# A change to a kernel

A Trainium2 kernel in Tile for eight cores. Each change is traced through the code before it is run; then its result is given, and at the end why.

## The inputs

From the reference program:

~~~python
kernel_name = 'mk_adaln_d1_jaxref_r8_f3fc06'
~~~

The reference program's inputs, by name, type and shape, before any split over the cores:

~~~text
L0_attn_x: bfloat16 [8, 512, 128]
L0_attn_norm_w: bfloat16 [128]
L0_attn_W_v: bfloat16 [128, 128]
L0_attn_W_a: bfloat16 [2176, 128]
L0_attn_W_out: bfloat16 [128, 128]
L0_ffn_router_weight: bfloat16 [8, 128]
L0_ffn_router_bias: bfloat16 [8]
L0_ffn_gate_up_proj: bfloat16 [8, 512, 128]
L0_ffn_gate_up_proj_bias: bfloat16 [8, 512]
L0_ffn_down_proj: bfloat16 [8, 128, 256]
L0_ffn_down_proj_bias: bfloat16 [8, 128]
L0_c: bfloat16 [8, 128]
L0_wmod: bfloat16 [128, 768]
~~~

## The kernel

This version passes the check below.

~~~python
from concourse import mybir
import concourse.bass as bass
BF = mybir.dt.bfloat16
F16 = mybir.dt.float16
F32 = mybir.dt.float32
U32 = mybir.dt.uint32
A = mybir.ActivationFunctionType
OP = mybir.AluOpType
AX = mybir.AxisListType
T, D, H, M, E, I = 512, 128, 8, 16, 8, 256
TB = 128
NB = T // TB
NBD = 3
L = 16
C = TB // L
TP = TB // 2
ALL = ("core_a", "core_b", "hbm")
DELTA = 4
def input_shard_spec():
    return {"L0_attn_x": (ALL, None, None), "L0_c": (ALL, None)}
def kernel(tc, ins, outs):
    nc = tc.nc
    out = outs[0]
    x_d, c_d, wmod_d = ins["L0_attn_x"], ins["L0_c"], ins["L0_wmod"]
    nw_d, wv_d, wa_d, wo_d = ins["L0_attn_norm_w"], ins["L0_attn_W_v"], ins["L0_attn_W_a"], ins["L0_attn_W_out"]
    rw_d, rb_d = ins["L0_ffn_router_weight"], ins["L0_ffn_router_bias"]
    gu_d, gub_d = ins["L0_ffn_gate_up_proj"], ins["L0_ffn_gate_up_proj_bias"]
    dn_d, dnb_d = ins["L0_ffn_down_proj"], ins["L0_ffn_down_proj_bias"]
    V, S, G, P, SY = nc.vector, nc.scalar, nc.gpsimd, nc.tensor, nc.sync
    with tc.tile_pool(name="cst", bufs=1) as cp, tc.tile_pool(name="wk", bufs=2) as wk, \
            tc.tile_pool(name="big", bufs=2, space=bass.MemoryType.PSUM) as pbig, \
            tc.tile_pool(name="scan", bufs=3, space=bass.MemoryType.PSUM) as pscan, \
            tc.tile_pool(name="misc", bufs=1, space=bass.MemoryType.PSUM) as pmisc:
        S.preload_act_table_set("natural_log_exp_and_others")
        cT = cp.tile([128, 1], BF, name="cT")
        SY.dma_start(cT[:], c_d[:, :].rearrange("o d -> d o"))
        wmod = cp.tile([128, 768], BF, name="wmod")
        S.dma_start(wmod[:], wmod_d[:, :])
        xs = cp.tile([128, NB, D], BF, name="xs")
        SY.dma_start(xs[:], x_d[0].rearrange("(k p) d -> p k d", p=128))
        waT = cp.tile([128, H * M * (M + 1)], BF, name="waT")
        SY.dma_start(waT[:], wa_d[:, :], transpose=True)
        nw = cp.tile([128, 1], BF, name="nw")
        G.dma_start(nw[:], nw_d[:].rearrange("(d o) -> d o", o=1))
        wvT = cp.tile([128, 128], BF, name="wvT")
        SY.dma_start(wvT[:], wv_d[:, :], transpose=True)
        woT = cp.tile([128, 128], BF, name="woT")
        SY.dma_start(woT[:], wo_d[:, :], transpose=True)
        guT = cp.tile([128, E, 512], BF, name="guT")
        for q in range(4):
            SY.dma_start(guT[:, 2 * q:2 * q + 2, :].rearrange("p e o -> p (e o)"),
                         gu_d[2 * q:2 * q + 2].rearrange("e o d -> (e o) d"), transpose=True)
        dnT = cp.tile([128, 2, E, 128], BF, name="dnT")
        for q in range(2):
            SY.dma_start_transpose(dnT[:, q].rearrange("p e d -> p (e d)"),
                                   dn_d[:, :, q * 128:(q + 1) * 128].rearrange("e d i -> (e d) i"))
        ones = cp.tile([128, 128], BF, name="ones")
        V.memset(ones[:], 1.0)
        cm5 = cp.tile([128, 8], F32, name="cm5")
        V.memset(cm5[:], -0.5)
        istk = cp.tile([128, 18], BF, name="istk")
        V.memset(istk[:], 0.0)
        mones = cp.tile([128, 1], BF, name="mones")
        V.memset(mones[:], -1.0)
        BD = [cp.tile([128, TP, 128, 2], BF, name=f"BD{b}") for b in range(NBD)]
        def bdz(b, q, n=1024):
            return BD[b][:].rearrange("p a c t -> p (a c t)").bitcast(U32)[:, q * n:(q + 1) * n]
        V.memset(bdz(0, 0), 0)
        for q in range(1, 4):
            V.tensor_copy(bdz(0, q), bdz(0, 0))
        ident = cp.tile([128, 128], BF, name="ident")
        G.affine_select(ident[:], ones[:], [[-1, 128]], OP.is_equal, 0.0, base=0, channel_multiplier=1)
        bo0 = cp.tile([128, 8, 16], BF, name="bo0")
        G.affine_select(bo0[:], ones[:].rearrange("p (h i) -> p h i", h=8), [[-16, 8], [0, 16]], OP.is_ge, 0.0, base=0, channel_multiplier=1)
        bo = cp.tile([128, 8, 16], BF, name="bo")
        G.affine_select(bo[:], bo0[:], [[16, 8], [0, 16]], OP.is_ge, 0.0, base=15, channel_multiplier=-1)
        bof = bo[:].rearrange("p h i -> p (h i)")
        negsel = cp.tile([128, 16, 128], BF, name="negsel")
        G.affine_select(negsel[:].rearrange("p i (h j) -> p i h j", h=8), mones[:, 0:1].unsqueeze(2).unsqueeze(3).to_broadcast([128, 16, 8, 16]),
                        [[-1, 16], [-16, 8], [0, 16]], OP.is_equal, 0.0, base=0, channel_multiplier=1)
        sumsel = cp.tile([128, 144], BF, name="sumsel")
        rw = cp.tile([E, 128], BF, name="rw")
        G.dma_start(rw[:], rw_d[:, :])
        rbp = cp.tile([128, E], BF, name="rbp")
        gub = cp.tile([128, E, 128], BF, name="gub")
        dnb = cp.tile([128, 128], BF, name="dnb")
        sel4 = cp.tile([128, 4, TB], BF, name="sel4")
        def late_consts():
            G.memset(sumsel[:], 0)
            G.affine_select(sumsel[:, 15:143].rearrange("p (h i) -> p h i", h=8), bo[:], [[0, 8], [1, 16]], OP.is_equal, 0.0, base=0, channel_multiplier=0)
            for q in range(8):
                G.memset(bdz(1, q), 0)
            G.affine_select(sel4[:], ones[:, 0:1].unsqueeze(2).to_broadcast([128, 4, TB]), [[-1, 4], [0, TB]], OP.is_equal, 0.0, base=0, channel_multiplier=1)
            for t in (rbp, dnb):
                G.memset(t[:], 0)
            G.memset(gub[:].rearrange("p e o -> p (e o)").bitcast(U32), 0)
            G.dma_start(rbp[0:1, :], rb_d[:].rearrange("(o e) -> o e", o=1))
            G.dma_start(gub[0:4], gub_d[:, :].rearrange("e (q p) -> q e p", q=4))
            G.dma_start(dnb[0:E, :], dnb_d[:, :])
            for b in range(2, NBD):
                for q in range(8):
                    G.memset(bdz(b, q), 0)
        sc = cp.tile([128, 4], F32, name="sc")
        S.activation(sc[:, 0:1], cT[:], A.Exp, scale=-1.0)
        V.tensor_scalar(sc[:, 1:2], sc[:, 0:1], 1.0, None, op0=OP.add)
        V.reciprocal(sc[:, 2:3], sc[:, 1:2])
        V.tensor_tensor(sc[:, 3:4], sc[:, 2:3], cT[:], op=OP.mult)
        s3 = cp.tile([128, 2], BF, name="s3")
        V.tensor_copy(s3[:, 0:1], sc[:, 3:4])
        V.tensor_tensor(s3[:, 1:2], sc[:, 3:4], s3[:, 0:1], op=OP.subtract)
        sB3 = cp.tile([128, 2, 128], BF, name="sB3")
        V.tensor_copy(sB3[:], s3[:].unsqueeze(2).to_broadcast([128, 2, 128]))
        pm = pbig.tile([128, 1024], F32, name="pm", tag="big")
        for o, n in ((0, 256), (256, 128), (512, 128)):
            wo = {0: 0, 256: 256, 512: 640}[o]
            for k in range(2):
                P.matmul(pm[:, o:o + n], sB3[:, k, :], wmod[:, wo:wo + n], start=(k == 0), stop=(k == 1))
        mod = cp.tile([128, 4, 128], BF, name="mod")
        V.tensor_scalar(mod[:, 1, :], pm[:, 128:256], 1.0, None, op0=OP.add)
        S.copy(mod[:, 0, :], pm[:, 0:128])
        pT = pmisc.tile([128, 2], F32, name="pT", tag="misc")
        for q in range(2):
            for k in range(2):
                P.matmul(pT[:, q:q + 1], wmod[:, (3 + q) * 128:(4 + q) * 128], s3[:, k:k + 1], start=(k == 0), stop=(k == 1))
        gab = cp.tile([128, 2, 128], F32, name="gab")
        mT = cp.tile([128, 2], F32, name="mT")
        S.copy(gab[:, 0], pm[:, 256:384])
        S.copy(gab[:, 1], pm[:, 512:640])
        S.copy(mT[:], pT[:])
        def stats(xap, nk):
            mv = wk.tile([128, nk, 2], F32, name=f"mv{nk}")
            for k in range(nk):
                st = wk.tile([128, 6], F32, name="st", bufs=4)
                V.bn_stats(st[:], xap[:, k, :])
                V.bn_aggr(mv[:, k, :], st[:])
            ve = wk.tile([128, nk], F32, name=f"ve{nk}")
            V.tensor_scalar(ve[:], mv[:, :, 1], 1e-5, None, op0=OP.add)
            return mv, ve
        xg = cp.tile([128, NB, D], F32, name="xg")
        hnT = cp.tile([128, T], BF, name="hnT")
        mv, ve = stats(xs[:], NB)
        rs = cp.tile([128, 2, NB], F32, name="rs")
        S.activation(rs[:, 0], ve[:], A.Ln)
        S.activation(rs[:, 1], rs[:, 0], A.Exp, scale=-0.5)
        h = cp.tile([128, NB, D], BF, name="h")
        ssq = cp.tile([128, NB], F32, name="ssq")
        rr = cp.tile([128, 3, NB], F32, name="rr")
        nwf = cp.tile([128, 1], F32, name="nwf")
        for k in range(NB):
            V.tensor_scalar(h[:, k, :], xs[:, k, :], mv[:, k, 0:1], rs[:, 1, k:k + 1], op0=OP.subtract, op1=OP.mult)
        for k in range(NB):
            V.tensor_tensor(h[:, k], h[:, k], mod[:, 1, :], op=OP.mult)
            V.tensor_tensor(h[:, k], h[:, k], mod[:, 0, :], op=OP.add)
            sq = wk.tile([128, D], BF, name="sq", bufs=1)
            S.activation(sq[:], h[:, k, :], A.Square, accum_out=ssq[:, k:k + 1])
            V.tensor_scalar(rr[:, 0, k:k + 1], ssq[:, k:k + 1], 1.0 / D, 1e-5, op0=OP.mult, op1=OP.add)
            S.activation(rr[:, 1, k:k + 1], rr[:, 0, k:k + 1], A.Ln)
            S.activation(rr[:, 2, k:k + 1], rr[:, 1, k:k + 1], A.Exp, scale=-0.5)
        V.tensor_copy(nwf[:], nw[:])
        for k in range(NB):
            hn = wk.tile([128, D], BF, name="hn")
            V.tensor_scalar(hn[:], h[:, k, :], rr[:, 2, k:k + 1], None, op0=OP.mult)
            pt = pscan.tile([128, D], BF, name="pt", tag="ps")
            P.transpose(pt[:], hn[:], ident[:])
            V.tensor_scalar(hnT[:, k * 128:(k + 1) * 128], pt[:], nwf[:], None, op0=OP.mult)
        for q in range(4, 8):
            S.copy(bdz(0, q), bdz(0, 0))
        waTm = waT[:].rearrange("d (h i m) -> d i h m", h=H, i=M)
        waR = cp.tile([128, M, H, 16], BF, name="waR")
        for q in range(4):
            (V.tensor_copy if q % 2 == 0 else S.copy)(waR[:, 4 * q:4 * q + 4], waTm[:, 4 * q:4 * q + 4, :, 1:17])
        nident = cp.tile([128, 128], BF, name="nident")
        V.tensor_scalar(nident[:], ident[:], -1.0, None, op0=OP.mult)
        late_consts()
        def late_setup():
            with nc.allow_low_precision(reason="0/1 values"):
                V.tensor_reduce(istk[:, 0:16], ident[:].rearrange("p (h i) -> p i h", h=8), axis=AX.X, op=OP.add)
            gt = cp.tile([128, 2, 128], F32, name="gt")
            for k in range(2):
                V.tensor_scalar(gt[:, k], gab[:, k], 0.0, 2.0, op0=OP.is_ge, op1=OP.mult)
                V.tensor_scalar(gt[:, k], gt[:, k], -1.0, None, op0=OP.add)
                V.tensor_tensor(gab[:, k], gt[:, k], gab[:, k], op=OP.mult)
                V.scalar_tensor_tensor(mod[:, 2 + k, :], gab[:, k], 0.25, gt[:, k], op0=OP.max, op1=OP.mult)
            modT = cp.tile([128, 2], F32, name="modT")
            V.tensor_copy(modT[:, 0:1], mT[:, 0:1])
            V.tensor_scalar(modT[:, 1:2], mT[:, 1:2], 1.0, None, op0=OP.add)
            woTg = cp.tile([128, 128], BF, name="woTg")
            V.tensor_tensor(woTg[:], woT[:], mod[:, 2, :], op=OP.mult)
            prw = pmisc.tile([128, E], BF, name="prw", tag="misc")
            P.transpose(prw[:], rw[:], ident[0:E, 0:E])
            rwT = cp.tile([128, E], BF, name="rwT")
            V.tensor_copy(rwT[:], prw[:])
            G.tensor_tensor(xg[:], h[:], mod[:, 2:3, :].to_broadcast([128, NB, D]), op=OP.mult)
            G.tensor_tensor(xg[:], xg[:], xs[:], op=OP.add)
            wtp = cp.tile([128, 128], BF, name="wtp")
            G.memset(wtp[:], 0)
            return modT, woTg, rwT, wtp
        ebv, av, stv, bpv, ssv = {}, {}, {}, {}, {}
        def phase_a(b):
            hb = hnT[:, b * TB:(b + 1) * TB]
            mxs = []
            for g in range(2):
                pl = pbig.tile([128, 8, TB], F32, name="pl", tag="big")
                for m in range(8):
                    P.matmul(pl[:, m, :], waT[:, 8 * g + m::17], hb, start=True, stop=True)
                mx = wk.tile([128, TB], BF, name=f"mx{g}")
                V.tensor_reduce(mx[:], pl[:].rearrange("p m t -> p t m"), axis=AX.X, op=OP.max)
                mxs.append(mx)
            p16 = pmisc.tile([128, 2, TB], F32, name="p16", tag="misc")
            P.matmul(p16[:, 0, :], waT[:, 16::17], hb, start=True, stop=True)
            mxa = wk.tile([128, TB], BF, name="mxa")
            V.tensor_tensor(mxa[:], mxs[0][:], mxs[1][:], op=OP.max)
            mxf = wk.tile([128, TB], BF, name="mxf")
            V.tensor_tensor(mxf[:], p16[:, 0, :], mxa[:], op=OP.max)
            Eb = wk.tile([128, TP, M, 2], BF, name="Eb")
            for g in range(2):
                pe = pbig.tile([128, 8, TP, 2], F32, name="pe", tag="big")
                for q in range(8):
                    i = 8 * g + q
                    pq = pe[:, q].rearrange("p a t -> p (a t)")
                    P.matmul(pq, waR[:, i].rearrange("d h j -> d (h j)"), hb, start=True, stop=False)
                    P.matmul(pq, negsel[:, i, :], mxf[:], start=False, stop=True)
                S.activation(Eb[:, :, 8 * g:8 * g + 8, :], pe[:].rearrange("p q a t -> p a q t"), A.Exp)
            pv = pmisc.tile([128, 2, TB], F32, name="pv", tag="misc")
            P.matmul(pv[:, 0, :], waT[:, 0::17], hb, start=True, stop=False)
            P.matmul(pv[:, 0, :], nident[:], mxf[:], start=False, stop=True)
            P.matmul(pv[:, 1, :], wvT[:], hb, start=True, stop=True)
            e0 = wk.tile([128, TB], BF, name="e0")
            S.activation(e0[:], pv[:, 0, :], A.Exp)
            wvb = wk.tile([128, TB], BF, name="wvb", bufs=NB)
            V.tensor_tensor(wvb[:], pv[:, 1, :], e0[:], op=OP.mult)
            psm = pmisc.tile([128, TB], F32, name="psm", tag="misc")
            for i in range(M):
                P.matmul(psm[:], sumsel[:, 15 - i:143 - i], Eb[:, :, i, :], start=(i == 0), stop=False)
            P.matmul(psm[:], ident[:], e0[:], start=False, stop=True)
            r = wk.tile([128, C, L], F32, name="r", bufs=NB)
            ls = wk.tile([128, TB], F32, name="ls")
            S.activation(ls[:], psm[:], A.Ln)
            S.activation(r[:].rearrange("p c l -> p (c l)"), ls[:], A.Exp, scale=-1.0)
            ebv[b] = Eb
            av[b] = (r, wvb)
        def scatter(b):
            Eb = ebv[b]
            for hh in range(H):
                SY.dma_start(BD[b % NBD][16 * hh:16 * hh + 16, :, 16 * hh:16 * hh + 16, :], Eb[16 * hh:16 * hh + 16])
        def bdw(b, t):
            return BD[b % NBD][:, t // 2, :, t % 2]
        def scan_step(b, l):
            if l == 0:
                stv[b] = wk.tile([128, C, L, 18], BF, name="St", bufs=NB)
            St, (r, wvb) = stv[b], av[b]
            wvl = wvb[:].rearrange("p (c l) -> p c l", c=C)
            ps = pscan.tile([128, C, 17], F32, name="ps")
            for c in range(C):
                rhs = istk[:, 0:17] if l == 0 else St[:, c, l - 1, 0:17]
                P.matmul(ps[:, c, :], bdw(b, c * L + l), rhs, start=(c == 0), stop=False)
            P.matmul(ps[:, :, 16], ident[:], wvl[:, :, l], start=False, stop=True)
            V.tensor_tensor(St[:, :, l, 0:17], ps[:], r[:, :, l:l + 1].to_broadcast([128, C, 17]), op=OP.mult)
        def maps(b):
            St = stv[b]
            BS = wk.tile([128, C, 8, 16], BF, name="BS", bufs=1)
            for q in range(0, C, 4):
                V.tensor_tensor(BS[:, q:q + 4], St[:, q:q + 4, L - 2, 0:16].unsqueeze(2).to_broadcast([128, 4, 8, 16]), bo[:].unsqueeze(1).to_broadcast([128, 4, 8, 16]), op=OP.mult)
            pb = pbig.tile([128, C, 128], F32, name="pb", tag="big")
            for c in range(C):
                P.matmul(pb[:, c, :], BS[:, c].rearrange("p h j -> p (h j)"), bdw(b, c * L + L - 1), start=True, stop=True)
            BP = wk.tile([128, C, 128], BF, name="BP", bufs=1)
            S.copy(BP[:], pb[:])
            bpv[b] = BP
        def tail(b):
            St, (r, wvb), BP = stv[b], av[b], bpv[b]
            ss = wk.tile([128, C + 1], BF, name="ss", bufs=3)
            ssv[b] = ss
            if b == 0:
                V.memset(ss[:, 0:1], 0.0)
            else:
                V.tensor_copy(ss[:, 0:1], ssv[b - 1][:, C:C + 1])
            pr = wk.tile([128, C, L, 16], BF, name="pr", bufs=1)
            sB = wk.tile([128, C, 16], BF, name="sB")
            HC = C // 2
            for c in range(C):
                pc = pscan.tile([128, 1], F32, name="pc", tag="ps")
                P.matmul(pc[:], BP[:, c, :], ss[:, c:c + 1], start=True, stop=True)
                V.scalar_tensor_tensor(ss[:, c + 1:c + 2], pc[:], r[:, c, L - 1:L], St[:, c, L - 1, 16:17], op0=OP.mult, op1=OP.add)
                if c % 2 == 1:
                    yield
                if c % HC == HC - 2:
                    lo = c + 2 - HC
                    sd = wk.tile([128, HC, 16], BF, name="sd")
                    V.tensor_tensor(sd[:], istk[:, 0:16].unsqueeze(1).to_broadcast([128, HC, 16]), ss[:, lo:lo + HC].unsqueeze(2).to_broadcast([128, HC, 16]), op=OP.mult)
                    psb = pscan.tile([128, HC, 16], F32, name="psb", tag="ps")
                    P.matmul(psb[:], bof, sd[:], start=True, stop=True)
                    S.copy(sB[:, lo:lo + HC], psb[:])
                    (V if lo else G).tensor_tensor(pr[:, lo:lo + HC], St[:, lo:lo + HC, :, 0:16], sB[:, lo:lo + HC].unsqueeze(2).to_broadcast([128, HC, L, 16]), op=OP.mult)
            yield
            po = pmisc.tile([128, D], F32, name="po", tag="misc")
            P.matmul(po[:], St[:, :, :, 16].rearrange("p c l -> p (c l)"), woTg[:], start=True, stop=False)
            for j in range(16):
                P.matmul(po[:], pr[:, :, :, j].rearrange("p c l -> p (c l)"), woTg[:], start=False, stop=(j == 15))
            x1 = wk.tile([128, D], F32, name="x1", bufs=4)
            V.tensor_tensor(x1[:], po[:], xg[:, b, :], op=OP.add)
            yield
            mv, ve = stats(x1[:].unsqueeze(1), 1)
            rs = wk.tile([128, 1], F32, name="rs1")
            G.tensor_tensor(rs[:], ve[:], cm5[:, 0:1], op=OP.pow)
            z2 = wk.tile([128, D], BF, name="z2", bufs=1)
            V.tensor_scalar(z2[:], x1[:], mv[:, 0, 0:1], rs[:], op0=OP.subtract, op1=OP.mult)
            pt2 = pmisc.tile([128, D], BF, name="pt2", tag="misc")
            P.transpose(pt2[:], z2[:], ident[:])
            h2 = wk.tile([128, TB], BF, name="h2", bufs=3)
            V.tensor_scalar(h2[:], pt2[:], modT[:, 1:2], modT[:, 0:1], op0=OP.mult, op1=OP.add)
            yield
            plr = pmisc.tile([128, E], F32, name="plr", tag="misc")
            P.matmul(plr[:], h2[:], rwT[:], start=True, stop=False)
            P.matmul(plr[:], ones[:], rbp[:], start=False, stop=True)
            lg = wk.tile([128, E], F32, name="lg")
            V.tensor_copy(lg[:], plr[:])
            t8 = wk.tile([128, 8], F32, name="t8")
            V.max(t8[:], lg[:])
            ld = wk.tile([128, E], F32, name="ld")
            V.tensor_scalar(ld[:], lg[:], t8[:, 0:1], None, op0=OP.subtract)
            th = wk.tile([128, E], F32, name="th")
            S.activation(th[:], ld[:], A.Tanh, scale=0.5)
            dv = wk.tile([128, E], F32, name="dv")
            V.tensor_scalar(dv[:], th[:], -1.0, 1.0, op0=OP.mult, op1=OP.add)
            V.reciprocal(dv[:], dv[:])
            ee = wk.tile([128, E], F32, name="ee")
            V.scalar_tensor_tensor(ee[:], th[:], 1.0, dv[:], op0=OP.add, op1=OP.mult)
            em = wk.tile([128, E], F32, name="em")
            es = wk.tile([128, 1], F32, name="es")
            V.scalar_tensor_tensor(em[:], lg[:], t8[:, 3:4], ee[:], op0=OP.is_ge, op1=OP.mult, accum_out=es[:])
            er = wk.tile([128, 1], F32, name="er")
            V.reciprocal(er[:], es[:])
            V.tensor_scalar(wtp[:, 0:E], em[:], er[:], None, op0=OP.mult)
            yield
            pw = pbig.tile([128, E, TB], F32, name="pw", tag="big")
            for e in range(E):
                P.matmul(pw[:, e, :], wtp[:, e:e + 1].to_broadcast([128, 128]), ident[:], start=True, stop=True)
            wB = wk.tile([128, E, TB], BF, name="wB", bufs=2)
            S.copy(wB[:], pw[:])
            pwt = pmisc.tile([128, 128], BF, name="pwt", tag="misc")
            P.transpose(pwt[:], wtp[:], ident[:])
            wT = wk.tile([128, 128], BF, name="wT", bufs=3)
            V.tensor_copy(wT[:], pwt[:])
            yield
            act = wk.tile([128, E, 2, TB], BF, name="act", bufs=2)
            for ep in range(E // 2):
                pg = pbig.tile([128, 2, 4, TB], F32, name="pg", tag="big")
                for ei in range(2):
                    e = 2 * ep + ei
                    P.matmul(pg[:, ei].rearrange("p q t -> p (q t)"), gub[:, e, :], sel4[:].rearrange("p q t -> p (q t)"), start=True, stop=False)
                    for q in range(4):
                        P.matmul(pg[:, ei, q, :], guT[:, e, q * 128:(q + 1) * 128], h2[:], start=False, stop=(q == 3))
                sg = wk.tile([128, 2, 2, TB], BF, name="sg", bufs=3)
                S.activation(sg[:], pg[:, :, 0:2, :], A.Silu, scale=1.702)
                ur = wk.tile([128, 2, 2, TB], F16, name="ur")
                S.activation(ur[:], pg[:, :, 2:4, :], A.Relu, bias=7.0)
                uc = wk.tile([128, 2, 2, TB], BF, name="uc", bufs=3)
                V.tensor_scalar(uc[:], ur[:], 14.0, -6.0, op0=OP.min, op1=OP.add)
                G.tensor_tensor(uc[:], uc[:], wB[:, 2 * ep:2 * ep + 2, :].unsqueeze(2).to_broadcast([128, 2, 2, TB]), op=OP.mult)
                V.tensor_scalar(sg[:], sg[:], 7.0 * 1.702 * 0.9999933057, 1.0 / 1.702, op0=OP.min, op1=OP.mult)
                V.tensor_tensor(act[:, 2 * ep:2 * ep + 2], sg[:], uc[:], op=OP.mult)
                yield
            yield
            pd = pmisc.tile([128, D], F32, name="pd", tag="misc")
            P.matmul(pd[:], wT[:], dnb[:], start=True, stop=False)
            for e in range(E):
                for q in range(2):
                    P.matmul(pd[:], act[:, e, q, :], dnT[:, q, e, :], start=False, stop=(e == E - 1 and q == 1))
            yg = wk.tile([128, D], F32, name="yg", bufs=1)
            V.tensor_tensor(yg[:], pd[:], mod[:, 3, :], op=OP.mult)
            y = wk.tile([128, D], BF, name="y", bufs=3)
            V.tensor_tensor(y[:], yg[:], x1[:], op=OP.add)
            ev = wk.tile([128, 8, D], BF, name="ev", bufs=1)
            V.tensor_copy(ev[:, 0, 0:2], yg[:, 0:2])
            with tc.collective(replica_groups=[list(range(8))], shared_outs=[ev[:]], sems=1) as cc:
                (recv,) = cc.sems
                cc.remote_dma_broadcast_einops(ev[:], y[:], remote_sem=recv, repeat="R p f -> S p R f")
                cc.wait_inc(recv, 16, acquire=[ev[:]])
            SY.dma_start(out[:, b * TB:(b + 1) * TB, :].rearrange("r p d -> p r d"), ev[:])
        def block(b):
            for l in range(L):
                scan_step(b, l)
                yield
            maps(b)
            if b + NBD < NB:
                scatter(b + NBD)
            yield
            yield from tail(b)
        phase_a(0)
        scatter(0)
        modT, woTg, rwT, wtp = late_setup()
        starts = [DELTA * b for b in range(NB)]
        starts[3] = L + 1
        gens = {b: block(b) for b in range(NB)}
        u = 0
        while gens:
            for b in range(1, NB):
                if u == DELTA * (b - 1) + 1:
                    phase_a(b)
                    if b < NBD:
                        scatter(b)
            for b in list(gens):
                if u >= starts[b] and next(gens[b], 0) == 0:
                    del gens[b]
            u += 1
~~~

## The check

Each version is built for the chip and then run in the instruction-level simulator with its race detector on. The run must end, and the outputs must be finite and agree with the reference within bounds. A version can fail by a data race, a semaphore race, a deadlock, NaN or inf, wrong values, a read of memory that it has not written, or a refusal by the build. The simulator fills memory that was never written with NaN and refuses most reads of bytes that still belong to an earlier tile. Tile gives a tile its slot at its first write; tiles of one tag take their slots in the order in which the code first writes them, while other ready work may be reordered; a deadlock over slots is found when the kernel is built.

## Change 1, to the kernel above

~~~diff
--- before.py
+++ after.py
@@ -15,7 +15,8 @@
 C = TB // L
 TP = TB // 2
 ALL = ("core_a", "core_b", "hbm")
-DELTA = 4
+TA = (0, 0, 8, 16)
+TS = (8, 18, 27, 36)
 def input_shard_spec():
     return {"L0_attn_x": (ALL, None, None), "L0_c": (ALL, None)}
 def kernel(tc, ins, outs):
@@ -56,6 +57,8 @@
                                    dn_d[:, :, q * 128:(q + 1) * 128].rearrange("e d i -> (e d) i"))
         ones = cp.tile([128, 128], BF, name="ones")
         V.memset(ones[:], 1.0)
+        epst = cp.tile([128, 1], F32, name="epst")
+        V.memset(epst[:], 1e-5)
         cm5 = cp.tile([128, 8], F32, name="cm5")
         V.memset(cm5[:], -0.5)
         istk = cp.tile([128, 18], BF, name="istk")
@@ -133,36 +136,33 @@
                 st = wk.tile([128, 6], F32, name="st", bufs=4)
                 V.bn_stats(st[:], xap[:, k, :])
                 V.bn_aggr(mv[:, k, :], st[:])
-            ve = wk.tile([128, nk], F32, name=f"ve{nk}")
-            V.tensor_scalar(ve[:], mv[:, :, 1], 1e-5, None, op0=OP.add)
-            return mv, ve
+            return mv
         xg = cp.tile([128, NB, D], F32, name="xg")
         hnT = cp.tile([128, T], BF, name="hnT")
-        mv, ve = stats(xs[:], NB)
+        mv = stats(xs[:], NB)
         rs = cp.tile([128, 2, NB], F32, name="rs")
-        S.activation(rs[:, 0], ve[:], A.Ln)
+        S.activation(rs[:, 0], mv[:, :, 1], A.Ln, bias=epst[:])
         S.activation(rs[:, 1], rs[:, 0], A.Exp, scale=-0.5)
         h = cp.tile([128, NB, D], BF, name="h")
         ssq = cp.tile([128, NB], F32, name="ssq")
         rr = cp.tile([128, 3, NB], F32, name="rr")
         nwf = cp.tile([128, 1], F32, name="nwf")
-        for k in range(NB):
+        def head(k):
             V.tensor_scalar(h[:, k, :], xs[:, k, :], mv[:, k, 0:1], rs[:, 1, k:k + 1], op0=OP.subtract, op1=OP.mult)
-        for k in range(NB):
             V.tensor_tensor(h[:, k], h[:, k], mod[:, 1, :], op=OP.mult)
             V.tensor_tensor(h[:, k], h[:, k], mod[:, 0, :], op=OP.add)
             sq = wk.tile([128, D], BF, name="sq", bufs=1)
             S.activation(sq[:], h[:, k, :], A.Square, accum_out=ssq[:, k:k + 1])
-            V.tensor_scalar(rr[:, 0, k:k + 1], ssq[:, k:k + 1], 1.0 / D, 1e-5, op0=OP.mult, op1=OP.add)
-            S.activation(rr[:, 1, k:k + 1], rr[:, 0, k:k + 1], A.Ln)
+            S.activation(rr[:, 1, k:k + 1], ssq[:, k:k + 1], A.Ln, scale=1.0 / D, bias=epst[:])
             S.activation(rr[:, 2, k:k + 1], rr[:, 1, k:k + 1], A.Exp, scale=-0.5)
-        V.tensor_copy(nwf[:], nw[:])
-        for k in range(NB):
             hn = wk.tile([128, D], BF, name="hn")
             V.tensor_scalar(hn[:], h[:, k, :], rr[:, 2, k:k + 1], None, op0=OP.mult)
             pt = pscan.tile([128, D], BF, name="pt", tag="ps")
             P.transpose(pt[:], hn[:], ident[:])
-            V.tensor_scalar(hnT[:, k * 128:(k + 1) * 128], pt[:], nwf[:], None, op0=OP.mult)
+            V.tensor_scalar(hnT[:, k * 128:(k + 1) * 128].rearrange("p (f c l) -> p c f l", f=2, c=C), pt[:].rearrange("p (c f l) -> p c f l", f=2, c=C),
+                            nwf[:], None, op0=OP.mult)
+        V.tensor_copy(nwf[:], nw[:])
+        head(0)
         for q in range(4, 8):
             S.copy(bdz(0, q), bdz(0, 0))
         waTm = waT[:].rearrange("d (h i m) -> d i h m", h=H, i=M)
@@ -190,22 +190,27 @@
             P.transpose(prw[:], rw[:], ident[0:E, 0:E])
             rwT = cp.tile([128, E], BF, name="rwT")
             V.tensor_copy(rwT[:], prw[:])
-            G.tensor_tensor(xg[:], h[:], mod[:, 2:3, :].to_broadcast([128, NB, D]), op=OP.mult)
-            G.tensor_tensor(xg[:], xg[:], xs[:], op=OP.add)
             wtp = cp.tile([128, 128], BF, name="wtp")
             G.memset(wtp[:], 0)
             return modT, woTg, rwT, wtp
+        def pin(i):
+            tc.keep_in_program_order(i)
         ebv, av, stv, bpv, ssv = {}, {}, {}, {}, {}
         def phase_a(b):
+            if b:
+                head(b)
             hb = hnT[:, b * TB:(b + 1) * TB]
             mxs = []
             for g in range(2):
                 pl = pbig.tile([128, 8, TB], F32, name="pl", tag="big")
                 for m in range(8):
-                    P.matmul(pl[:, m, :], waT[:, 8 * g + m::17], hb, start=True, stop=True)
+                    i = P.matmul(pl[:, m, :], waT[:, 8 * g + m::17], hb, start=True, stop=True)
+                    if m == 0 and b:
+                        pin(i)
                 mx = wk.tile([128, TB], BF, name=f"mx{g}")
                 V.tensor_reduce(mx[:], pl[:].rearrange("p m t -> p t m"), axis=AX.X, op=OP.max)
                 mxs.append(mx)
+                yield 1.0
             p16 = pmisc.tile([128, 2, TB], F32, name="p16", tag="misc")
             P.matmul(p16[:, 0, :], waT[:, 16::17], hb, start=True, stop=True)
             mxa = wk.tile([128, TB], BF, name="mxa")
@@ -213,14 +218,17 @@
             mxf = wk.tile([128, TB], BF, name="mxf")
             V.tensor_tensor(mxf[:], p16[:, 0, :], mxa[:], op=OP.max)
             Eb = wk.tile([128, TP, M, 2], BF, name="Eb")
+            ebv[b] = Eb
             for g in range(2):
                 pe = pbig.tile([128, 8, TP, 2], F32, name="pe", tag="big")
                 for q in range(8):
-                    i = 8 * g + q
-                    pq = pe[:, q].rearrange("p a t -> p (a t)")
-                    P.matmul(pq, waR[:, i].rearrange("d h j -> d (h j)"), hb, start=True, stop=False)
-                    P.matmul(pq, negsel[:, i, :], mxf[:], start=False, stop=True)
+                    P.matmul(pe[:, q].rearrange("p a t -> p (a t)"), waR[:, 8 * g + q].rearrange("d h j -> d (h j)"), hb, start=(q % 4 == 0), stop=False)
+                for q in range(8):
+                    P.matmul(pe[:, q].rearrange("p a t -> p (a t)"), negsel[:, 8 * g + q, :], mxf[:], start=False, stop=(q % 4 == 3))
                 S.activation(Eb[:, :, 8 * g:8 * g + 8, :], pe[:].rearrange("p q a t -> p a q t"), A.Exp)
+                yield 1.6
+            if b < NBD:
+                scatter(b)
             pv = pmisc.tile([128, 2, TB], F32, name="pv", tag="misc")
             P.matmul(pv[:, 0, :], waT[:, 0::17], hb, start=True, stop=False)
             P.matmul(pv[:, 0, :], nident[:], mxf[:], start=False, stop=True)
@@ -233,29 +241,35 @@
             for i in range(M):
                 P.matmul(psm[:], sumsel[:, 15 - i:143 - i], Eb[:, :, i, :], start=(i == 0), stop=False)
             P.matmul(psm[:], ident[:], e0[:], start=False, stop=True)
-            r = wk.tile([128, C, L], F32, name="r", bufs=NB)
+            yield 1.5
+            r = wk.tile([128, 2, C, L // 2], F32, name="r", bufs=NB)
             ls = wk.tile([128, TB], F32, name="ls")
             S.activation(ls[:], psm[:], A.Ln)
-            S.activation(r[:].rearrange("p c l -> p (c l)"), ls[:], A.Exp, scale=-1.0)
-            ebv[b] = Eb
+            i = S.activation(r[:].rearrange("p f c l -> p (f c l)"), ls[:], A.Exp, scale=-1.0)
             av[b] = (r, wvb)
-        def scatter(b):
+            if b == NB - 1:
+                tc.keep_in_program_order(S.preload_act_table_set("silu_and_others"))
+        def scatter(b, lo=0, hi=TP):
             Eb = ebv[b]
             for hh in range(H):
-                SY.dma_start(BD[b % NBD][16 * hh:16 * hh + 16, :, 16 * hh:16 * hh + 16, :], Eb[16 * hh:16 * hh + 16])
+                (G if hh % 2 else SY).dma_start(BD[b % NBD][16 * hh:16 * hh + 16, lo:hi, 16 * hh:16 * hh + 16, :], Eb[16 * hh:16 * hh + 16, lo:hi])
         def bdw(b, t):
+            c, f, l = t // L, (t % L) // 8, t % 8
+            t = f * 64 + c * 8 + l
             return BD[b % NBD][:, t // 2, :, t % 2]
         def scan_step(b, l):
             if l == 0:
                 stv[b] = wk.tile([128, C, L, 18], BF, name="St", bufs=NB)
             St, (r, wvb) = stv[b], av[b]
-            wvl = wvb[:].rearrange("p (c l) -> p c l", c=C)
+            wvl = wvb[:].rearrange("p (f c l) -> p f c l", f=2, c=C)[:, l // 8]
             ps = pscan.tile([128, C, 17], F32, name="ps")
             for c in range(C):
                 rhs = istk[:, 0:17] if l == 0 else St[:, c, l - 1, 0:17]
-                P.matmul(ps[:, c, :], bdw(b, c * L + l), rhs, start=(c == 0), stop=False)
-            P.matmul(ps[:, :, 16], ident[:], wvl[:, :, l], start=False, stop=True)
-            V.tensor_tensor(St[:, :, l, 0:17], ps[:], r[:, :, l:l + 1].to_broadcast([128, C, 17]), op=OP.mult)
+                i = P.matmul(ps[:, c, :], bdw(b, c * L + l), rhs, start=(c == 0), stop=False)
+                if l == 0 and c == 0:
+                    pin(i)
+            P.matmul(ps[:, :, 16], ident[:], wvl[:, :, l % 8], start=False, stop=True)
+            V.tensor_tensor(St[:, :, l, 0:17], ps[:], r[:, l // 8, :, l % 8].unsqueeze(2).to_broadcast([128, C, 17]), op=OP.mult)
         def maps(b):
             St = stv[b]
             BS = wk.tile([128, C, 8, 16], BF, name="BS", bufs=1)
@@ -281,9 +295,9 @@
             for c in range(C):
                 pc = pscan.tile([128, 1], F32, name="pc", tag="ps")
                 P.matmul(pc[:], BP[:, c, :], ss[:, c:c + 1], start=True, stop=True)
-                V.scalar_tensor_tensor(ss[:, c + 1:c + 2], pc[:], r[:, c, L - 1:L], St[:, c, L - 1, 16:17], op0=OP.mult, op1=OP.add)
+                V.scalar_tensor_tensor(ss[:, c + 1:c + 2], pc[:], r[:, 1, c, 7:8], St[:, c, L - 1, 16:17], op0=OP.mult, op1=OP.add)
                 if c % 2 == 1:
-                    yield
+                    yield 1.0
                 if c % HC == HC - 2:
                     lo = c + 2 - HC
                     sd = wk.tile([128, HC, 16], BF, name="sd")
@@ -292,15 +306,17 @@
                     P.matmul(psb[:], bof, sd[:], start=True, stop=True)
                     S.copy(sB[:, lo:lo + HC], psb[:])
                     (V if lo else G).tensor_tensor(pr[:, lo:lo + HC], St[:, lo:lo + HC, :, 0:16], sB[:, lo:lo + HC].unsqueeze(2).to_broadcast([128, HC, L, 16]), op=OP.mult)
-            yield
+            yield 2.0
             po = pmisc.tile([128, D], F32, name="po", tag="misc")
             P.matmul(po[:], St[:, :, :, 16].rearrange("p c l -> p (c l)"), woTg[:], start=True, stop=False)
             for j in range(16):
                 P.matmul(po[:], pr[:, :, :, j].rearrange("p c l -> p (c l)"), woTg[:], start=False, stop=(j == 15))
             x1 = wk.tile([128, D], F32, name="x1", bufs=4)
             V.tensor_tensor(x1[:], po[:], xg[:, b, :], op=OP.add)
-            yield
-            mv, ve = stats(x1[:].unsqueeze(1), 1)
+            yield 0.5
+            mv = stats(x1[:].unsqueeze(1), 1)
+            ve = wk.tile([128, 1], F32, name="ve")
+            V.tensor_scalar(ve[:], mv[:, 0, 1:2], 1e-5, None, op0=OP.add)
             rs = wk.tile([128, 1], F32, name="rs1")
             G.tensor_tensor(rs[:], ve[:], cm5[:, 0:1], op=OP.pow)
             z2 = wk.tile([128, D], BF, name="z2", bufs=1)
@@ -309,7 +325,7 @@
             P.transpose(pt2[:], z2[:], ident[:])
             h2 = wk.tile([128, TB], BF, name="h2", bufs=3)
             V.tensor_scalar(h2[:], pt2[:], modT[:, 1:2], modT[:, 0:1], op0=OP.mult, op1=OP.add)
-            yield
+            yield 2.5
             plr = pmisc.tile([128, E], F32, name="plr", tag="misc")
             P.matmul(plr[:], h2[:], rwT[:], start=True, stop=False)
             P.matmul(plr[:], ones[:], rbp[:], start=False, stop=True)
@@ -332,7 +348,7 @@
             er = wk.tile([128, 1], F32, name="er")
             V.reciprocal(er[:], es[:])
             V.tensor_scalar(wtp[:, 0:E], em[:], er[:], None, op0=OP.mult)
-            yield
+            yield 2.5
             pw = pbig.tile([128, E, TB], F32, name="pw", tag="big")
             for e in range(E):
                 P.matmul(pw[:, e, :], wtp[:, e:e + 1].to_broadcast([128, 128]), ident[:], start=True, stop=True)
@@ -342,7 +358,7 @@
             P.transpose(pwt[:], wtp[:], ident[:])
             wT = wk.tile([128, 128], BF, name="wT", bufs=3)
             V.tensor_copy(wT[:], pwt[:])
-            yield
+            yield 1.0
             act = wk.tile([128, E, 2, TB], BF, name="act", bufs=2)
             for ep in range(E // 2):
                 pg = pbig.tile([128, 2, 4, TB], F32, name="pg", tag="big")
@@ -360,8 +376,8 @@
                 G.tensor_tensor(uc[:], uc[:], wB[:, 2 * ep:2 * ep + 2, :].unsqueeze(2).to_broadcast([128, 2, 2, TB]), op=OP.mult)
                 V.tensor_scalar(sg[:], sg[:], 7.0 * 1.702 * 0.9999933057, 1.0 / 1.702, op0=OP.min, op1=OP.mult)
                 V.tensor_tensor(act[:, 2 * ep:2 * ep + 2], sg[:], uc[:], op=OP.mult)
-                yield
-            yield
+                yield 1.9
+            yield 1.0
             pd = pmisc.tile([128, D], F32, name="pd", tag="misc")
             P.matmul(pd[:], wT[:], dnb[:], start=True, stop=False)
             for e in range(E):
@@ -379,28 +395,35 @@
                 cc.wait_inc(recv, 16, acquire=[ev[:]])
             SY.dma_start(out[:, b * TB:(b + 1) * TB, :].rearrange("r p d -> p r d"), ev[:])
         def block(b):
+            G.tensor_tensor(xg[:, b], h[:, b], mod[:, 2, :], op=OP.mult)
+            G.tensor_tensor(xg[:, b], xg[:, b], xs[:, b], op=OP.add)
             for l in range(L):
                 scan_step(b, l)
-                yield
+                if b + NBD < NB and l == L // 2 - 1:
+                    late.append(b + NBD)
+                yield 0.8
             maps(b)
             if b + NBD < NB:
-                scatter(b + NBD)
-            yield
+                late.append(b + NBD)
+            yield 2.0
             yield from tail(b)
-        phase_a(0)
-        scatter(0)
+        late = []
+        for _ in phase_a(0):
+            pass
         modT, woTg, rwT, wtp = late_setup()
-        starts = [DELTA * b for b in range(NB)]
-        starts[3] = L + 1
-        gens = {b: block(b) for b in range(NB)}
-        u = 0
-        while gens:
-            for b in range(1, NB):
-                if u == DELTA * (b - 1) + 1:
-                    phase_a(b)
-                    if b < NBD:
-                        scatter(b)
-            for b in list(gens):
-                if u >= starts[b] and next(gens[b], 0) == 0:
-                    del gens[b]
-            u += 1
+        heap = []
+        for b in range(NB):
+            if b:
+                heap.append((TA[b], b, 0, phase_a(b)))
+            heap.append((TS[b], b, 1, block(b)))
+        halves = 0
+        while heap:
+            heap.sort(key=lambda e: e[:3])
+            t, b, k, g = heap.pop(0)
+            d = next(g, None)
+            if d is not None:
+                heap.append((t + d, b, k, g))
+            while late and 3 in av:
+                lb = late.pop(0)
+                scatter(lb, halves * (TP // 2), (halves + 1) * (TP // 2))
+                halves += 1
~~~

### Trace

1. The hunks in order.
 - Constants: DELTA is replaced by TA and TS.
 - `epst` [128,1] F32 is added.
 - `stats` loses `ve`; Ln takes `bias=epst[:]`.
 - The front loops become `head(k)`, and hnT is written in (f c l) order.
 - The `xg` ops leave late_setup for `block`.
 - `pin` is added. `phase_a` becomes a generator, `pe` start/stop flags change, and the scatter moves inside it.
 - `r` becomes [128,2,C,8]; an ACT table preload is added.
 - `scatter` takes halves and alternates G and SY; `bdw` and `scan_step` are re-indexed.
 - Yields carry numbers, and a heap replaces the `u` loop with a `late` list.

2. New `epst`: `V.memset(epst[:], 1e-5)` precedes `S.activation(rs[:, 0], mv[:, :, 1], A.Ln, bias=epst[:])`. It is a per-partition pointer bias, which the Trainium skill's ScalarE page allows. Ln(var+1e-5) and Ln(ssq/D+1e-5) are the old values. `rr[:, 0]` is now unwritten, and `head` reads only rr 1 and 2. The tail makes its own `ve` before `G.tensor_tensor(rs[:], ve[:], ...)`. Closed.

3. `head` ordering: does it read anything not yet written? `V.tensor_copy(nwf[:], nw[:])` stands before `head(0)`. mod rows 0 and 1, ident, mv and rs all come earlier. Python scope: the tail binds its own local `mv` and `rs`, so head's closure keeps the front ones. The mv tile is named mv4 and the tail's mv1, so they do not share a tag.

4. Token permutation. pt column t=c*16+f*8+l goes to hnT column f*64+c*8+l. Token 0 goes to 0, token 24 (c=1,f=1,l=0) to 72, token 127 to 127. p16, pe, pv, psm, e0 and wvb all inherit that order.
 - `bdw`: t=24 gives c=1, f=1, l=0, then 72, read as a=36, t%2=0. Eb's a axis is column//2, so this agrees.
 - r uses "p f c l -> p (f c l)"; scan reads `r[:, l // 8, :, l % 8]`. At l=0 that is f=0, l=0; at l=9 it is f=1, l=1; at l=15 it is f=1, l=7. The tail's `r[:, 1, c, 7:8]` is l=15.
 - wvl takes f=l//8, then l%8.
 - St stays (c, l), so po rows are natural tokens, matching xg and x1. The values agree.

5. `pe` flags: is a partial sum lost? pe is 8*128*4 = 4096 bytes, two banks. q=0..3 lie in bank 0 and q=4..7 in bank 1. start at q=0 clears bank 0; q=1..3 find clear bits and overwrite. q=4 does the same for bank 1. The negsel matmuls then add where bits are set. The Trainium skill's PSUM page gives exactly this idiom: the first-matmul flag only on the first matmul in a bank, with disjoint columns. PE matmuls to one bank keep queue order. Holds.

6. Heap trips. phase_a segments fall at T+0, 1, 2, 3.6, 5.2, 6.7. For b=1 that is 0..6.7, b=2 is 8..14.7, b=3 is 16..22.7. Blocks start at 8, 18, 27, 36, so head(b) and av[b] precede block(b) for every b. block reads `h[:, b]` and `mod[:, 2]`; both are written by then (late_setup for mod 2). Does a bare yield remain that returns None and drops a generator? The tail has eight yields; all eight carry a number, and so do those of phase_a and block. None remains.

7. Slots held over a yield. psm is written at T+5.2 and read by `S.activation(ls[:], psm[:], A.Ln)` at T+6.7, with tag misc at bufs=1. Can another misc tile come between?
 - b=1: 5.2 to 6.7, no block has started.
 - b=2: 13.2 to 14.7, block 0 is scanning (until 20.8), on tag ps.
 - b=3: 21.2 to 22.7, block 0 has done maps at 20.8 and tail(0) begins at 22.8; block 1 is scanning.
 tail(0)'s first misc tile, po, is at 28.8. No misc tile falls between, so no cycle.

8. Other held tiles. Tails start at 22.8, 32.8, 41.8, 50.8 and run 21.1.
 - BP (bufs=1) lives maps(0) 20.8 to 25.8; the next maps is at 30.8, then 39.8 against tail(1)'s 35.8, and 48.8 against 44.8.
 - pr (bufs=1): 23.8 to 28.8; next write 33.8.
 - wtp: written at tail+9, read at tail+11.5; the next tail writes at 41.8 against 34.3.
 - act (bufs=2): +12.5 to +21.1, at most one live beside a new one.
 - h2 (3): +6.5 to +18.2, at most two. wT (3), wB (2) and x1 (4) fit likewise.
 - mx0, mx1, mxf and Eb: phase_a bodies never overlap each other, and Eb(3) waits only for Eb(1), whose scatter and psm reads are past.
 Program order is therefore itself a feasible schedule, and pins that hold that order cannot close a cycle.

9. Late scatter. Only b=0 appends (0+3<4): at l=7, time 13.6, and after maps, 20.8. `while late and 3 in av` first holds at 22.7, when phase_a(3) sets av[3]. Both entries pop there: halves 0 gives a 0..31, halves 1 gives 32..63, so all of BD[0] is refilled. All reads of BD[0] by block 0 are written at or before 20.8, so the write-after-read is seen by Tile. block(3) reads from 36. ebv[3] is set in segment 2. No half is missing.

10. First scatters. BD[0] zeros come from the V and S copies before phase_a(0), and BD[1], BD[2] from `late_consts`. The scatter follows both Exp writes of Eb. Does the G queue overflow descriptors? The run for one partition and one a is 16*2 bf16 = 64 contiguous bytes, so 16*64 = 1024 pairs per DMA; at 16 bytes each that is 16 KiB, small beside a ring over 16 partitions of the 16 KiB carveout. No transpose, so the Pool queue is legal. Suspicion dropped.

11. The preload of silu_and_others comes after r(3)'s Exp at 22.7, and every front Ln/Exp is earlier in the code. A pin that keeps program order leaves no Exp behind it; the tail uses Tanh, Silu, Relu and copies. The Trainium skill says the back end puts a load before each activation that needs one. Whether the set holds Tanh is not printed. The definitions of `keep_in_program_order` and the preload's return value are not printed either; nothing in the lines shows a misuse.

12. Operand legality. `pt` is a PSUM read in bf16 on VectorE with three free dims, fine. G's xg operands all lie in SBUF. The scan multiply has one PSUM input and one SBUF input. SBUF growth is a few hundred bytes at most.

13. Weighing. No certain fault emerged. The riskiest new access is psm held over a yield on a one-slot tag; it is closed by TA and TS, which put tail(0) at 22.8 after psm(3)'s read at 22.7. The permuted index is closed by `t = f * 64 + c * 8 + l`. The remaining doubt is the unprinted pin and preload calls. The forecast is a pass.

Verdict before the run: it passes the check (chance of passing: 82 in 100).

### Result

The version passed the check.

## Why change 1 passed

A near version read memory that it had not written, or went out of bounds:

~~~text
concourse.bass_interp.WorkerFailure: Worker process crashed during simulation: 1 (exit code 1), 2 (exit code 1), 3 (exit code 1), 4 (exit code 1), 5 (exit code 1), 6 (exit code 1), 7 (exit code 1), 8 (exit code 1)
Worker 1 raised RuntimeError: Attempt to read data for sbuf tensor h_212 (id: 47) accessed memory that's partially uninitialized
(The other workers' errors are in this exception's `raised`, and on stderr.)
~~~

From that version to this one:

~~~diff
--- before.py
+++ after.py
@@ -191,6 +191,4 @@
             rwT = cp.tile([128, E], BF, name="rwT")
             V.tensor_copy(rwT[:], prw[:])
-            G.tensor_tensor(xg[:], h[:], mod[:, 2:3, :].to_broadcast([128, NB, D]), op=OP.mult)
-            G.tensor_tensor(xg[:], xg[:], xs[:], op=OP.add)
             wtp = cp.tile([128, 128], BF, name="wtp")
             G.memset(wtp[:], 0)
@@ -255,5 +253,5 @@
             Eb = ebv[b]
             for hh in range(H):
-                SY.dma_start(BD[b % NBD][16 * hh:16 * hh + 16, lo:hi, 16 * hh:16 * hh + 16, :], Eb[16 * hh:16 * hh + 16, lo:hi])
+                (G if hh % 2 else SY).dma_start(BD[b % NBD][16 * hh:16 * hh + 16, lo:hi, 16 * hh:16 * hh + 16, :], Eb[16 * hh:16 * hh + 16, lo:hi])
         def bdw(b, t):
             c, f, l = t // L, (t % L) // 8, t % 8
@@ -398,4 +396,6 @@
             SY.dma_start(out[:, b * TB:(b + 1) * TB, :].rearrange("r p d -> p r d"), ev[:])
         def block(b):
+            G.tensor_tensor(xg[:, b], h[:, b], mod[:, 2, :], op=OP.mult)
+            G.tensor_tensor(xg[:, b], xg[:, b], xs[:, b], op=OP.add)
             for l in range(L):
                 scan_step(b, l)
~~~

The easiest place to break was `xg`. The change splits the front loops into `head(k)`: only `head(0)` runs before `late_setup()`, and `head(1)` to `head(3)` run inside `phase_a(b)`. So `h[:, 1]` to `h[:, 3]` are unwritten while `late_setup` is traced.

The near version kept `G.tensor_tensor(xg[:], h[:], mod[:, 2:3, :]...)` there, reading all four blocks. Its message names `h_212` as partially uninitialized, which fits one block written and three not. The message names no instruction, but that line is the only read of the whole `h` in that version: every other read takes one block, after `head` has written that block. Tile orders a read after writes already traced; it cannot make it await a write that the code issues later.

Here each block reads its own slice: `G.tensor_tensor(xg[:, b], h[:, b], mod[:, 2, :], op=OP.mult)` at the start of `block(b)`. TA puts the first steps of `phase_a` for 1, 2, 3 at 0, 8, 16, and TS starts those blocks at 18, 27, 36, so `head(b)` always comes first. The tail reads only `xg[:, b, :]`.

In the starting kernel the same whole-`h` lines were safe because the first two of the three `for k in range(NB)` loops had filled `h` before `late_setup()`. The rule, that unwritten memory may as a rule not be read, comes from the check and the message.

On a chip. No chip run of this version is shown, and a pass in the simulator leaves that open.

The trace in hindsight. The forecast was right. Step 6 decided it: it put `head(b)` before `block(b)` and checked `h[:, b]` by name, though step 13 ranked psm's slot as the riskiest place.

Step 8's numbers hold on a recount: the tail's yields before its final segment sum to 4 + 2 + 0.5 + 2.5 + 2.5 + 1 + 7.6 + 1 = 21.1, `wtp` is written at 6.5 + 2.5 = 9, and `pw` and `pwt` read it at 9 + 2.5 = 11.5. No step of the trace was found false.

The result settles the doubt about the unprinted pin and preload calls for the simulator only.

To carry over. When a loop that fills a tile is split so that later blocks are filled inside generators, check every read of the whole tile that is still traced before those generators run.
